# A change to a kernel

A Trainium2 kernel in raw Bass for eight cores. Each change is traced through the code before it is run; then its result is given, and at the end why.

## The inputs

The reference program's inputs, by name, type and shape, before any split over the cores:

~~~text
x: float32 [4, 512, 512]
ctx_2048: float32 [4, 512, 512]
L0_attn_Wq: float32 [512, 512]
L0_attn_bq: float32 [512]
L0_attn_Wk: float32 [512, 512]
L0_attn_bk: float32 [512]
L0_attn_Wv: float32 [512, 512]
L0_attn_bv: float32 [512]
L0_attn_Wo: float32 [512, 512]
L0_attn_bo: float32 [512]
L0_ffn_gate_w: float32 [2816, 512]
L0_ffn_down_w: float32 [512, 1408]
L0_ffn_gate_norm_w: float32 [512]
L0_ffn_down_norm_w: float32 [1408]
L1_attn_W_qkv: float32 [512, 6144]
L1_attn_conv_w: float32 [6144, 1, 4]
L1_attn_W_z: float32 [512, 2048]
L1_attn_W_b: float32 [512, 16]
L1_attn_W_a: float32 [512, 16]
L1_attn_dt_bias: float32 [16]
L1_attn_A_log: float32 [16]
L1_attn_norm_weight: float32 [128]
L1_attn_W_out: float32 [2048, 512]
L1_xattn_Wh: float32 [4, 128, 128]
L1_xattn_wg_w: float32 [512, 512]
L1_xattn_wo_w: float32 [512, 512]
L1_xattn_gn_gamma: float32 [512]
L1_xattn_gn_beta: float32 [512]
L1_ffn_Wc: float32 [1024, 512]
L1_ffn_temperature: float32 []
L1_ffn_genes: float32 [1024, 64]
L1_ffn_Wd: float32 [512, 64]
L1_ffn_Wu: float32 [512, 64]
L1_ffn_norm_w: float32 [512]
L1_ffn_scale: float32 []
~~~

## The kernel

This version passes the check below. Parts that the changes do not touch are left out, as marked.

~~~python
from contextlib import ExitStack
import numpy as np
import concourse.bass as bass
from concourse import mybir
F32 = mybir.dt.float32
BF16 = mybir.dt.bfloat16
ALU = mybir.AluOpType
ACT = mybir.ActivationFunctionType
AX = mybir.AxisListType
P = 128
CORES = 8
B, SEQ, D = 4, 512, 512
OWN = SEQ // CORES
OWN_TILES = B * OWN // P
# ... lines 15 to 23 left out
class Steps:
    def __init__(self, sem, names):
        self.sem, self.names, self.last = sem, list(names), -1
        assert len(set(self.names)) == len(self.names)
    def start(self):
        return self.sem, len(self.names)
    def step(self, name):
        self.last = (self.last + 1) % len(self.names)
        assert self.names[self.last] == name, (self.names[self.last], name)
        return self.sem, 1
    def now(self, i, name):
        return self.sem, max(i * len(self.names) + len(self.names) + self.names.index(name) + 1, 1)
    def before(self, i, name):
        return self.now(i - 1, name)
def each(name, n):
    return [f"{name}{i}" for i in range(n)]
def wide(ap, n):
    return ap.unsqueeze(2).to_broadcast([ap.shape[0], ap.shape[1], n])
# ... lines 42 to 44 left out
        def sb(name, shape, dt=F32):
            return ctx.enter_context(nc.sbuf_tensor("la_" + name, shape, dt))
# ... lines 47 to 50 left out
        x_t = [sb(f"x_t{d}", [P, KT, SEQ]) for d in range(2)]
# ... lines 52 to 58 left out
        def sem(name):
            return ctx.enter_context(nc.semaphore("la_" + name))
# ... lines 61 to 262 left out
        def sb(name, shape, dt=F32):
            return ctx.enter_context(nc.sbuf_tensor("xa_" + name, shape, dt))
# ... lines 265 to 272 left out
        def sem(name):
            return ctx.enter_context(nc.semaphore("xa_" + name))
# ... lines 275 to 278 left out
        pe_turn = Steps(sem("pe_turn"), [f"turn{j}{g}" for j, g in groups])
# ... lines 280 to 298 left out
        def has(t):
            return 0 <= t < TILES
# ... lines 301 to 323 left out
                pool.tensor_tensor(x_tok[:, t, :], x_tok[:, t, :], mixed[:, :], ALU.add).then_inc(*res_did.step("did"))
# ... lines 325 to 501 left out
                dve.tensor_tensor(mixed[:, :], mix_bank[:, :], spread[:, :], ALU.mult).then_inc(*mixed_did.step("did"))
# ... lines 503 to 581 left out
    S = 2
    with ExitStack() as ctx:
        def sb(name, shape, dt=F32):
            return ctx.enter_context(nc.sbuf_tensor("tf_" + name, shape, dt))
# ... lines 586 to 589 left out
        tanh = [sb(f"tanh{k}", [P, CHUNK]) for k in range(2)]
        h, square = [[sb(f"h{s}{d}", [P, INTER]) for s in range(S)] for d in range(2)], sb("square", [P, INTER])
# ... lines 592 to 604 left out
        def sem(name):
            return ctx.enter_context(nc.semaphore("tf_" + name))
        norms_in, ident_ready, std_did, rstd_did, shift_did = (sem(n) for n in ("norms_in", "ident_ready", "std_did", "rstd_did", "shift_did"))
        PAIRS = TILES // S
# ... lines 609 to 614 left out
        act_input, act_gate, act_output = (Steps(sem(n), names) for n, names in (
            ("act_input", both("round", "xq", "xq_t")), ("act_gate", parts("tanh")[0:5] + ["square0"] + parts("tanh")[5:] + both("square")[1:] + both("std")),
            ("act_output", ["round0", "round1", "hq0", "hq_t0", "hq1", "hq_t1"])))
        dve_input, dve_gate, dve_output = (Steps(sem(n), names) for n, names in (
            ("dve_input", [f"{n}{s}" for s in range(S) for n in ("xn", "max", "scale", "half")]),
            ("dve_gate", parts("gated", "h")),
            ("dve_output", [f"{n}{s}" for s in range(S) for n in ("max", "rms", "scale", "back")] + both("hq_t")
             + [f"{n}{s}" for s in range(S) for n in ("res", "stats", "moments", "kept")])))
        pool_input, pool_gate, pool_output = (Steps(sem(n), names) for n, names in (
            ("pool_input", both("clip")), ("pool_gate", both("hn")), ("pool_output", both("clip"))))
        block = ctx.enter_context(nc.Block())
        def has(i):
            return 0 <= i < PAIRS
# ... lines 628 to 777 left out
                def output(step, s):
                    if has(i):
                        step(i, s)
# ... lines 781 to 882 left out
                def output(step, s):
                    if has(i):
                        step(i, s)
# ... lines 886 to 911 left out
def delta_attention(nc, A, x_tok, x_own, squares, columns, psum, later):
    H, C, S, TAPS, HP = 16, TPB, 2, 4, P // 2
    PAIRS = H * B // S
    Q, K, V, Z = range(4)
    HALO = OWN + TAPS - 1
# ... lines 917 to 921 left out
    KEYS, TOKENS, VALUES, GRAMS, SCALES, HEADS = 5, 5, 4, 4, 8, 3
    SOLVED = 3
    with ExitStack() as outer:
        x_t = outer.enter_context(nc.sbuf_tensor("da_x_t", [P, KT, B, SEQ], F32))
        sum_q = outer.enter_context(nc.sbuf_tensor("da_sum_q", [P, OWN_TILES, H], F32))
        sum_o = outer.enter_context(nc.sbuf_tensor("da_sum_o", [P, OWN_TILES, H], F32))
        norm_col = outer.enter_context(nc.sbuf_tensor("da_norm_col", [P, 1], F32))
        w_out_in = outer.enter_context(nc.semaphore("da_w_out_in"))
        o_own = x_tok[:, 0:TILES // 2, :].rearrange("p t d -> p (t d)").rearrange("p (a h n) -> p a h n", a=OWN_TILES, h=H)
        n_both = [x_tok[:, TILES // 2 + d * S:TILES // 2 + (d + 1) * S, :].rearrange("p s (c n) -> p s c n", c=C) for d in range(GRAMS)]
        w_out = x_t[:, :, :, :].rearrange("p c b n -> p (c b) n")
        with ExitStack() as ctx:
            def sb(name, shape, dt=F32):
                return ctx.enter_context(nc.sbuf_tensor("da_" + name, shape, dt))
            def sem(name):
                return ctx.enter_context(nc.semaphore("da_" + name))
            def two(name, shape, dt=F32):
                return [sb(f"{name}{s}", shape, dt) for s in range(S)]
# ... lines 940 to 943 left out
            g_log, neg_decay, decay_end = (sb(n, [P, TILES, H]) for n in ("g_log", "neg_decay", "decay_end"))
            own_decay = sb("own_decay", [P, OWN_TILES, H])
# ... lines 946 to 950 left out
            sums, eps_sums, inv_sums = (sb(n, [P, S, C]) for n in ("sums", "eps_sums", "inv_sums"))
# ... lines 952 to 959 left out
            w_ba = v_tok[3][:, 0, 0, :].rearrange("p (c n) -> p c n", c=KT)
# ... lines 961 to 1003 stand in the diff
            blocks_in_did, inverses_out = sem("blocks_in_did"), sem("inverses_out")
            grams_out, u_in = ([sem(f"{n}{d}") for d in range(2)] for n in ("grams_out", "u_in"))
            block = ctx.enter_context(nc.Block())
            def blocks(ap):
                return ap.rearrange("p (c n) -> p c n", n=P)
# ... lines 1009 to 1011 left out
            def has(i):
                return 0 <= i < PAIRS
            def at(i, s):
                return i // 2, i % 2 * 2 + s
            def chunks_of(i, s, ap):
                h, b = at(i, s)
                return ap[:, b * C:(b + 1) * C, h]
# ... lines 1019 to 1021 left out
            def own_rows(s):
                return slice(s * OWN, (s + 1) * OWN)
            def keys(i, s, c):
                return k_feat[i % KEYS][:, s, c * P:(c + 1) * P]
# ... lines 1026 to 1032 left out
            def _(sp):
# ... lines 1034 to 1077 left out
                for h in range(2):
                    weights_of(h)
# ... lines 1080 to 1086 stand in the diff
                    if it % 2 == 1 and has(it - 3):
                        inverses_of(it // 2 - 1)
# ... lines 1089 to 1095 left out
                sp.wait_ge(*pe_project[1].now(PAIRS - 1, "v"))
                sp.wait_ge(*pe_query.now(H - 1, "z"))
# ... lines 1098 to 1104 stand in the diff
                    if n >= 8:
                        pe.wait_ge(*(dve_pre if n % 2 else act_pre).now(0, f"x_t{n - 8}"))
# ... lines 1107 to 1155 left out
                def turn_v(i, s):
                    pe.wait_ge(*dve_project[s].now(i, "silu_v"))
                    pe.wait_ge(*(act_turn[0].now(i, "v_tok") if s else dve_turn[1].now(i, "n_t")))
                    for c in range(C):
# ... lines 1160 to 1182 stand in the diff
                        pe.wait_ge(*dve_turned.now(i, "t"))
                        pe.wait_ge(*dve_invert[s].now(i - 1, "u_decay"))
# ... lines 1185 to 1191 left out
                def off_both(i, s, l):
# ... lines 1193 to 1200 left out
                    for left, right in pairs_of(l):
                        for c in range(C):
                            mm = pe.matmul(out[left, C * HP + c * z:C * HP + (c + 1) * z], y[s][right, c, :],
# ... lines 1204 to 1222 stand in the diff
                    pe.wait_ge(*act_scan[s].now(i, f"rest{c}"))
                    pe.matmul(first[s], k_tok[i % TOKENS][:, s, c, :], rest[s][:, :], start=True, stop=True) \
                        .then_inc(*pe_scan[s].step(f"grow{c}"))
                def recall(i, s, c):
# ... lines 1227 to 1244 stand in the diff
                    pe.wait_ge(*dve_project[0].now(2 * h + 1, "tap_v3"))
# ... lines 1246 to 1252 stand in the diff
                for it in range(PAIRS + SOLVED + 1):
                    a, n, r = it, it - SOLVED, it - SOLVED - 1
                    def products(s, which, *steps):
                        if has(a):
                            project(a, s, which, steps)
                    def scan(i, step, *args):
                        if has(i):
# ... lines 1260 to 1319 stand in the diff
                for n in range(0, TILES, 2):
                    act.wait_ge(*pe_pre.now(0, f"x_t{n}"))
# ... lines 1322 to 1353 left out
                def tanh(i, s, n, name):
                    act.wait_ge(*dve_project[s].now(i, f"tap_{name}3"))
                    act.wait_ge(*(dve_project[s].now(i, "silu_k") if n else dve_project[s].now(i - 1, "silu_v")))
                    act.activation(half_tanh[s][:, :], v_feat[s][:, :] if n else k_feat[i % KEYS][:, s, :], ACT.Tanh, scale=0.5) \
                        .then_inc(*act_project[s].step(f"tanh_{name}"))
                def turned_k(i, s):
# ... lines 1360 to 1365 stand in the diff
                    act.wait_ge(*act_root.now(i - 1, "root"))
                    for c in range(C):
# ... lines 1368 to 1376 left out
                def turned_v(i, s):
                    act.wait_ge(*pe_turn[s].now(i, "v"))
                    act.wait_ge(*dve_scan[s].now(i - VALUES, "rhs3"))
                    act.wait_ge(*act_root.now(i, "root"))
                    for c in range(C):
                        did = act.activation(v_tok[i % VALUES][:, s, c, :], turn_bank[:, c * P:(c + 1) * P], ACT.Copy,
# ... lines 1383 to 1391 stand in the diff
                    for left, right in pairs_of(l):
                        did = act.activation(y[right, :, :], invert_bank[s][right, 0:C * z].rearrange("p (c n) -> p c n", n=z),
                                             ACT.Copy, scale=-1.0)
                    did.then_inc(*act_invert[s].step(f"yt{l}"))
                def weighted(i, s, c):
# ... lines 1397 to 1400 left out
                    else:
                        act.activation(delta[s][:, :], second[s], ACT.Copy, scale=gain(i, s, c, 0)) \
# ... lines 1403 to 1434 stand in the diff
                for it in range(PAIRS + SOLVED + 1):
                    a, n, r = it, it - SOLVED, it - SOLVED - 1
                    def scan(i, step, *args):
                        if has(i):
                            for s in range(S):
# ... lines 1440 to 1490 stand in the diff
                pool.memset(t_[:, :, :, :], 0.0).then_inc(*pool_pre.step("zero_t"))
# ... lines 1492 to 1500 stand in the diff
                    pool.memset(blocks_inv[:, :, :], 0.0).then_inc(*pool_solve.step("clear"))
                    pool.wait_ge(*pool_solve.now(h, "clear"))
# ... lines 1503 to 1506 left out
                    for j in range(Z0 - 1, 0, -1):
# ... lines 1508 to 1513 left out
                            .then_inc(*pool_solve.step(f"outer{j}"))
                        pool.wait_ge(*pool_solve.now(h, f"outer{j}"))
# ... lines 1516 to 1523 stand in the diff
                for h in range(H):
# ... lines 1525 to 1530 left out
                for i in range(PAIRS - 3, PAIRS):
# ... lines 1532 to 1538 stand in the diff
                    dve.tensor_copy(x_t[:, n % KT, n // KT, :], psum[n % 8][:, :]).then_inc(*dve_pre.step(f"x_t{n}"))
# ... lines 1540 to 1574 left out
                def silu(i, s, n, name):
                    conv = v_feat[s] if n else k_feat[i % KEYS][:, s, :]
                    dve.wait_ge(*act_project[s].now(i, f"tanh_{name}"))
# ... lines 1578 to 1585 stand in the diff
                    dve.tensor_scalar(eps_sums[:, s, :], sums[:, s, :], 1e-6, None, ALU.add).then_inc(*dve_turn[s].step("eps"))
# ... lines 1587 to 1612 left out
                def double5(i, s):
# ... lines 1614 to 1616 left out
                    dve.tensor_copy(t_[right, s, :, left], new(s, right, C * z, z)).then_inc(*dve_invert[s].step("t5"))
                    for left, right in pairs_of(5):
                        did = dve.tensor_copy(inverse(i, s)[left, :, right], new(s, left, C * HP, z))
                    did.then_inc(*dve_invert[s].step("u5"))
# ... lines 1621 to 1627 stand in the diff
                    dve.wait_ge(*pe_invert[s].now(i, "uu6"))
                    left, right = pairs_of(6)[0]
                    dve.tensor_tensor(u[right, :, right], u[right, :, right], d_t[s][right, :, right], ALU.mult) \
# ... lines 1631 to 1645 stand in the diff
                    dve.wait_ge(*act_query.now(h, "tanh"))
                    dve.scalar_tensor_tensor(q_own[h % HEADS][:, :, :], q_own[h % HEADS][:, :, :], 1.0, conv_q[:, :, :],
                                             ALU.add, ALU.mult).then_inc(*dve_query.step("silu"))
# ... lines 1649 to 1655 stand in the diff
                    dve.wait_ge(*pe_scan[s].now(i, f"state_k{c}"))
                    dve.scalar_tensor_tensor(rhs[s][:, :], first[s], chunk_of(i, s, c, neg_decay), v_tok[i % VALUES][:, s, c, :],
                                             ALU.mult, ALU.add).then_inc(*dve_scan[s].step(f"rhs{c}"))
                def carry(i, s, c):
                    dve.wait_ge(*pe_scan[s].now(i, f"grow{c}"))
                    if c == 0:
                        dve.tensor_copy(state[s][:, :], first[s]).then_inc(*dve_scan[s].step("state0"))
# ... lines 1663 to 1673 stand in the diff
                    a, n, r = it, it - SOLVED, it - SOLVED - 1
                    def scan(i, step, *args):
                        if has(i):
# ... lines 1677 to 1721 stand in the diff
def delta_outputs(nc, A, x_own, gated, sum_o, sum_q, norm_col, w_out, w_out_in, squares, columns, psum, held):
    H, T = gated.shape[2], OWN_TILES
    with ExitStack() as ctx:
        def sb(name, shape, dt=F32):
            return ctx.enter_context(nc.sbuf_tensor("do_" + name, shape, dt))
        def sem(name):
            return ctx.enter_context(nc.semaphore("do_" + name))
# ... lines 1729 to 1808 left out
        def sb(name, shape):
            return ctx.enter_context(nc.sbuf_tensor("rt_" + name, shape, F32, side="right"))
# ... lines 1811 to 1816 left out
        def sem(name):
            return ctx.enter_context(nc.semaphore("rt_" + name))
# ... lines 1819 to 1835 left out
    H, T, S = D // P, OWN_TILES, B // OWN_TILES
# ... lines 1837 to 1839 left out
        def sb(name, shape, dt=F32):
            return ctx.enter_context(nc.sbuf_tensor("rt_" + name, shape, dt))
        def sem(name):
            return ctx.enter_context(nc.semaphore("rt_" + name))
        x_t, q_t, q_back = sb("x_t", [P, KT, T * P]), sb("q_t", [P, H, T * P]), sb("q_back", [P, H, T * P])
        attn, mixed_ctx = [sb(f"attn{d}", [P, TPB, OWN]) for d in range(2)], [sb(f"mixed_ctx{d}", [P, T * P]) for d in range(2)]
        gate, mixed, mixed_t, y, square = (sb(n, [P, T, D]) for n in ("gate", "mixed", "mixed_t", "y", "square"))
# ... lines 1847 to 1851 left out
        pe_score, pe_mix, pe_out = (Steps(sem(n), ["did"]) for n in ("pe_score", "pe_mix", "pe_out"))
# ... lines 1853 to 2027 left out
        def sb(name, shape):
            return ctx.enter_context(nc.sbuf_tensor("gt_" + name, shape, F32))
# ... lines 2030 to 2045 left out
    ROUNDS, S = 4, OWN_TILES
    MARK = -3.0e38
    with ExitStack() as ctx:
        def sb(name, shape, dt=F32):
            return ctx.enter_context(nc.sbuf_tensor("gf_" + name, shape, dt))
        def sem(name):
            return ctx.enter_context(nc.semaphore("gf_" + name))
        def two(name, shape):
            return [sb(f"{name}{s}", shape) for s in range(S)]
        w_c, genes, w_down, w_up, norm, scalars = (tables.w_c, tables.genes, tables.w_down, tables.w_up, tables.norm, tables.scalars)
        w_c_in, weights_in, genes_in = tables.w_c_in, tables.weights_in, tables.genes_in
        xn, x_t = two("xn", [P, D]), two("x_t", [P, KT, P])
# ... lines 2058 to 2233 left out
        def sb(name, shape, scope=ctx):
            return scope.enter_context(nc.sbuf_tensor(name, shape, F32))
# ... lines 2236 to 2271 left out
    decay = np.exp(-np.arange(SEQ, dtype=np.float32) / np.float32(SEQ)).astype(np.float32)[order]
# ... lines 2273 to 2335 left out
~~~

## The check

Each version is built for the chip and then run in the instruction-level simulator with its race detector on. The run must end, and the outputs must be finite and agree with the reference within bounds. A version can fail by a data race, a semaphore race, a deadlock, NaN or inf, wrong values, a read of memory that it has not written, or a refusal by the build. The simulator fills memory that was never written with NaN and refuses most reads of bytes that still belong to an earlier tile. The race detector takes semaphore waits and drains, with what follows from them, as order. Queue order serves between TensorE's matmuls and transposes, except in the row-tile case below; on another engine it does not order a compute instruction's write after an earlier compute instruction's read, whatever the distance. It also counts as data races, when nothing orders them, two engines on one PSUM bank and 32-partition quadrant, reads included; two matmuls from different row tiles of one tiling mode into one bank and quadrant; and two Pool instructions in which different Q7 cores both read or both write the same 16 partitions, the cores being counted from each operand's start partition. A wait on an engine's compute instruction covers its earlier compute instructions. Most reads of SBUF or PSUM bytes last written under another tensor's name are refused, padding included.

## Change 1, to the kernel above

~~~diff
--- before.py
+++ after.py
@@ -961,43 +961,51 @@
             ba_rows = v_tok[3][:, 1, :, :].rearrange("p c n -> p (c n)")
             blocks_in, blocks_inv = (sb(n, [BLOCKS, Z0, Z0]) for n in ("blocks_in", "blocks_inv"))
             outer_product = sb("outer_product", [BLOCKS, Z0 * Z0 // 4])
-            p_t = [[sb(f"p_t{s}{d}", [P, OWN]) for d in range(2)] for s in range(S)]
-            rest, delta, state, rhs, o_state = (two(n, [P, P]) for n in ("rest", "delta", "state", "rhs", "o_state"))
+            p_t = [sb(f"p_t{d}", [P, S, OWN]) for d in range(2)]
+            rest, delta, state, rhs = (two(n, [P, P]) for n in ("rest", "delta", "state", "rhs"))
+            o_state = sb("o_state", [P, P])
             conv_q, square_q = sb("conv_q", [P, B, OWN]), sb("square_q", [P, B, OWN])
             q_own = [sb(f"q_own{d}", [P, B, OWN]) for d in range(HEADS)]
             z_gate = [sb(f"z_gate{d}", [P, OWN_TILES, P]) for d in range(HEADS)]
             project_bank, turn_bank = psum[0:2], psum[2]
             invert_bank, scan_bank, side_bank = psum[3:5], psum[5:7], psum[7]
             first, second = ([bank[:, n * P:(n + 1) * P] for bank in scan_bank] for n in range(2))
+            within, recalled, scores = (side_bank[:, n * P:(n + 1) * P] for n in range(3))
+            norm_sums = side_bank[:, 3 * P:3 * P + OWN_TILES]
+            query_bank = project_bank[0]
             once_in, w_in = sem("once_in"), [sem(f"w_in{d}") for d in range(2)]
             pe_pre = Steps(sem("pe_pre"), each("x_t", TILES) + ["ba", "turn_ba", "sums"])
             act_pre = Steps(sem("act_pre"), ["ident_b", "notyet_b"] + each("x_t", TILES)[0::2] + ["neg_a", "ba_rows", "tanh", "abs", "exp", "log", "decay", "to_end", "end"])
             dve_pre = Steps(sem("dve_pre"), each("x_t", TILES)[1::2] + ["own", "neg_a", "g_in", "beta", "g_sum", "g_log", "neg_decay", "beta_rest"])
-            own_in, own_decay_in = sem("own_in"), sem("own_decay_in")
+            own_in = sem("own_in")
             def staged(engine, stage, names):
                 return [Steps(sem(f"{engine}_{stage}{s}"), names) for s in range(S)]
             pe_project, pe_turn = staged("pe", "project", ["k", "v"]), staged("pe", "turn", ["k", "gram", "v"])
             pe_invert = staged("pe", "invert", ["yt5", "uu5", "yt6", "uu6"])
-            pe_side = staged("pe", "side", ["decay", "qk"])
+            pe_side = Steps(sem("pe_side"), each("decay", S))
+            pe_scores = Steps(sem("pe_scores"), ["qk"])
             pe_scan = staged("pe", "scan", ["w0", "grow0", "state_k1", "w1", "grow1", "state_k2", "w2", "grow2",
-                                            "state_k3", "w3", "within", "state_q"])
-            pe_query = Steps(sem("pe_query"), ["q", "z"])
-            pe_norm_q, dve_norm_q = Steps(sem("pe_norm_q"), ["sums"]), Steps(sem("dve_norm_q"), ["sums"])
+                                            "state_k3", "w3"])
+            pe_out = Steps(sem("pe_out"), ["out"])
+            pe_query = Steps(sem("pe_query"), ["q", "z", "norms"])
             act_project = staged("act", "project", ["tap_k", "tanh_k", "tap_v", "tanh_v"])
             act_turn = staged("act", "turn", ["k_tok", "sums", "v_tok"])
             act_root = Steps(sem("act_root"), ["root"])
             act_invert = staged("act", "invert", ["yt5", "yt6"])
-            act_side = staged("act", "side", ["decay"])
-            act_scan = staged("act", "scan", ["rest0", "rest1", "rest2", "delta", "o_state"])
+            act_side = Steps(sem("act_side"), each("decay", S))
+            act_scan = staged("act", "scan", ["rest0", "rest1", "rest2", "delta"])
             act_query = Steps(sem("act_query"), ["tap", "tanh", "square", "tanh_z"])
-            act_output = Steps(sem("act_output"), ["square"])
+            act_output = Steps(sem("act_output"), ["o_state"])
+            act_squared = Steps(sem("act_squared"), ["square"])
             dve_project = staged("dve", "project", [f"tap_{n}{k}" if k else f"silu_{n}" for n in "kv" for k in (1, 2, 3, 0)])
             dve_turn = staged("dve", "turn", ["eps", "inv", "scales", "n_t"])
             dve_turned = Steps(sem("dve_turned"), ["t"])
-            dve_invert = staged("dve", "invert", ["t5", "u5", "u_left", "u_right", "u_decay", "p_t"])
-            dve_scan = staged("dve", "scan", ["state0", "rhs1", "state1", "rhs2", "state2", "rhs3", "o"])
-            dve_query = Steps(sem("dve_query"), ["tap1", "tap2", "tap3", "silu", "z_gate"])
-            pool_decay = staged("pool", "decay", ["gm"])
+            dve_invert = staged("dve", "invert", ["t5", "u5", "u_left", "u_right", "u_decay"])
+            dve_scores = Steps(sem("dve_scores"), ["p_t"])
+            dve_output = Steps(sem("dve_output"), ["o"])
+            dve_scan = staged("dve", "scan", ["state0", "rhs1", "state1", "rhs2", "state2", "rhs3"])
+            dve_query = Steps(sem("dve_query"), ["tap1", "tap2", "tap3", "silu", "z_gate", "norms"])
+            pool_decay = Steps(sem("pool_decay"), each("gm", S))
             pool_pre = Steps(sem("pool_pre"), ["zero0", "zero1", "zero_t"])
             pool_output = Steps(sem("pool_output"), ["gated"])
             pool_solve = Steps(sem("pool_solve"), ["clear", "eye"] + [f"{n}{j}" for j in range(Z0 - 1, 0, -1) for n in ("outer", "row")])
@@ -1080,7 +1088,7 @@
                 sp.wait_ge(*act_pre.now(0, "decay"))
                 for b in range(B):
                     sp.dma_start(own_decay[own_rows(b % S), b // S, :], decay[P - OWN:P, b * C + C - 1, :]) \
-                        .then_inc(own_decay_in, 16)
+                        .then_inc(own_in, 16)
                 for it in range(PAIRS + 2):
                     if it % 2 == 0 and 2 <= it // 2 + 1 < H:
                         weights_of(it // 2 + 1)
@@ -1098,7 +1106,7 @@
                 sp.dma_start(w_out, A["w_out"].rearrange("(h p) n -> p h n", p=P)).then_inc(w_out_in, 16)
             @block.tensor
             def _(pe):
-                for e in (pe_pre, *pe_project, *pe_turn, *pe_invert, *pe_side, *pe_scan, pe_query, pe_norm_q):
+                for e in (pe_pre, *pe_project, *pe_turn, *pe_invert, pe_side, pe_scores, *pe_scan, pe_out, pe_query):
                     pe.sem_inc(*e.start())
                 for n in range(TILES):
                     b, c = divmod(n, KT)
@@ -1160,23 +1168,24 @@
                         mm = pe.transpose(turn_bank[:, c * P:(c + 1) * P], v_feat[s][:, c * P:(c + 1) * P], ident)
                     mm.then_inc(*pe_turn[s].step("v"))
                 def norms(h):
-                    pe.wait_ge(*dve_invert[1].now(2 * h + 1 - SOLVED, "p_t"))
                     pe.wait_ge(*act_query.now(h, "square"))
                     for t in range(OWN_TILES):
-                        mm = pe.matmul(side_bank[:, t:t + 1], square_q[:, t * S:(t + 1) * S, :].rearrange("p b n -> p (b n)"),
+                        mm = pe.matmul(norm_sums[:, t:t + 1], square_q[:, t * S:(t + 1) * S, :].rearrange("p b n -> p (b n)"),
                                        squares[:, C_ONES, 0:1], start=True, stop=True)
-                    mm.then_inc(*pe_norm_q.step("sums"))
+                    mm.then_inc(*pe_query.step("norms"))
                 def decays(i, s):
-                    pe.wait_ge(*pool_decay[s].now(i, "gm"))
+                    pe.wait_ge(*pool_decay.now(i, f"gm{s}"))
                     if s:
-                        pe.wait_ge(*act_side[0].now(i, "decay"))
+                        pe.wait_ge(*act_side.now(i, "decay0"))
                     else:
-                        pe.wait_ge(*dve_invert[1].now(i - 1, "p_t"))
-                        pe.wait_ge(*dve_norm_q.now(min((i + SOLVED) // 2, H) - 1, "sums"))
+                        pe.wait_ge(*act_side.now(i - 1, "decay1"))
+                        pe.wait_ge(*dve_output.now(i - 2, "o"))
+                        pe.wait_ge(*dve_scores.now(i - 1, "p_t"))
+                        pe.wait_ge(*dve_query.now(min((i + SOLVED) // 2, H) - 1, "norms"))
                     pe.matmul(side_bank[:, :], squares[:, C_AFTER, :], gm[s][:, :, :].rearrange("p c n -> p (c n)"),
                               start=True, stop=False)
                     pe.matmul(side_bank[:, C * P - OWN:C * P], ident_b[:, :], notyet_b[:, P - OWN:P], start=False, stop=True) \
-                        .then_inc(*pe_side[s].step("decay"))
+                        .then_inc(*pe_side.step(f"decay{s}"))
                 def off_left(i, s, l):
                     out, z = invert_bank[s], 2 ** l
                     if l == 5:
@@ -1204,19 +1213,19 @@
                                            u[right, c, right], start=True, stop=True)
                     mm.then_inc(*pe_invert[s].step(f"uu{l}"))
                 def queries(i):
-                    pe.wait_ge(*act_side[1].now(i, "decay"))
+                    pe.wait_ge(*act_side.now(i, "decay1"))
                     pe.wait_ge(*dve_query.now(i // 2, "silu"))
                     for s in range(S):
                         h, b = at(i, s)
-                        pe.matmul(side_bank[:, s * OWN:(s + 1) * OWN], keys(i, s, C - 1), q_own[h % HEADS][:, b, :],
-                                  start=True, stop=True).then_inc(*pe_side[s].step("qk"))
+                        mm = pe.matmul(scores[:, own_rows(s)], keys(i, s, C - 1), q_own[h % HEADS][:, b, :], start=True, stop=True)
+                    mm.then_inc(*pe_scores.step("qk"))
                 def weigh(i, s, c):
                     if c:
                         pe.wait_ge(*dve_scan[s].now(i, f"rhs{c}"))
                     else:
                         pe.wait_ge(*dve_invert[s].now(i, "u_decay"))
                         pe.wait_ge(*act_turn[s].now(i, "v_tok"))
-                        pe.wait_ge(*dve_scan[s].now(i - 1, "o"))
+                        pe.wait_ge(*act_scan[s].now(i - 1, "delta"))
                     pe.matmul(second[s], inverse(i, s)[:, c, :], rhs[s][:, :] if c else v_tok[i % VALUES][:, s, 0, :],
                               start=True, stop=True).then_inc(*pe_scan[s].step(f"w{c}"))
                 def grow(i, s, c):
@@ -1227,18 +1236,20 @@
                     pe.wait_ge(*dve_scan[s].now(i, f"state{c - 1}"))
                     pe.matmul(first[s], keys(i, s, c), state[s][:, :], start=True, stop=True) \
                         .then_inc(*pe_scan[s].step(f"state_k{c}"))
-                def outputs(i, s):
-                    h, b = at(i, s)
-                    pe.wait_ge(*act_scan[s].now(i, "delta"))
-                    pe.wait_ge(*dve_invert[s].now(i, "p_t"))
-                    pe.matmul(first[s][own_rows(s), :], p_t[s][i % 2][:, :], delta[s][:, :], start=True, stop=True) \
-                        .then_inc(*pe_scan[s].step("within"))
-                    pe.matmul(second[s][own_rows(s), :], q_own[h % HEADS][:, b, :], state[s][:, :], start=True, stop=True) \
-                        .then_inc(*pe_scan[s].step("state_q"))
+                def outputs(i):
+                    pe.wait_ge(*act_side.now(min(i + 1, PAIRS - 1), "decay1"))
+                    pe.wait_ge(*dve_scores.now(i, "p_t"))
+                    pe.wait_ge(*dve_output.now(i - 1, "o"))
+                    for s in range(S):
+                        h, b = at(i, s)
+                        pe.wait_ge(*act_scan[s].now(i, "delta"))
+                        pe.matmul(within[own_rows(s), :], p_t[i % 2][:, s, :], delta[s][:, :], start=True, stop=True)
+                        mm = pe.matmul(recalled[own_rows(s), :], q_own[h % HEADS][:, b, :], state[s][:, :], start=True, stop=True)
+                    mm.then_inc(*pe_out.step("out"))
                 def own_queries(h):
                     pe.wait_ge(*dve_project[0].now(2 * h, "tap_v3"))
                     for c in range(KT):
-                        mm = pe.matmul(project_bank[0][:, 0:B * HALO].rearrange("p (b n) -> p b n", b=B), weights[h % 2][:, c, Q, :],
+                        mm = pe.matmul(query_bank[:, 0:B * HALO].rearrange("p (b n) -> p b n", b=B), weights[h % 2][:, c, Q, :],
                                        x_t[:, c, :, SEQ - HALO:SEQ], start=c == 0, stop=c == KT - 1)
                     mm.then_inc(*pe_query.step("q"))
                 def own_gates(h):
@@ -1246,7 +1257,7 @@
                     for t in range(OWN_TILES):
                         for c in range(KT):
                             for k in range(S):
-                                mm = pe.matmul(project_bank[0][own_rows(k), t * P:(t + 1) * P], x_t[:, c, t * S + k, SEQ - OWN:SEQ],
+                                mm = pe.matmul(query_bank[own_rows(k), t * P:(t + 1) * P], x_t[:, c, t * S + k, SEQ - OWN:SEQ],
                                                weights[h % 2][:, c, Z, :], start=c == 0, stop=c == KT - 1)
                     mm.then_inc(*pe_query.step("z"))
                 gates_and_decays()
@@ -1260,60 +1271,62 @@
                             for s in range(S):
                                 step(i, s, *args)
                     if it == SOLVED:
-                        pe.wait_ge(own_decay_in, 16 * B)
+                        pe.wait_ge(own_in, 32 * B)
+                    products(0, 0, 0, 1)
                     scan(r, weigh, 0)
-                    products(0, 0, 0, 1)
-                    if has(a - 1):
-                        turn_v(a - 1, 1)
+                    products(0, 0, 2, 3)
                     scan(r, grow, 0)
-                    products(0, 0, 2, 3)
                     if it == 0:
                         decay_sums()
                         pe.wait_ge(*act_pre.now(0, "end"))
+                    products(1, 0, 0, 1)
                     scan(r, recall, 1)
-                    products(1, 0, 0, 1)
+                    products(1, 0, 2, 3)
                     scan(r, weigh, 1)
-                    products(1, 0, 2, 3)
+                    if has(a - 1):
+                        turn_v(a - 1, 1)
+                    if has(n):
+                        decays(n, 0)
                     scan(r, grow, 1)
                     if has(a):
                         turn_k(a, 0)
+                    products(0, 1, 0, 1)
                     scan(r, recall, 2)
-                    products(0, 1, 0, 1)
-                    if has(n):
-                        decays(n, 0)
                     if has(a):
                         gram(a, 0)
+                    scan(n, off_left, 5)
                     scan(r, weigh, 2)
-                    scan(n, off_left, 5)
                     products(0, 1, 2, 3)
                     scan(r, grow, 2)
+                    scan(n, off_both, 5)
                     if has(a):
                         turn_k(a, 1)
-                    scan(n, off_both, 5)
+                    scan(r, recall, 3)
                     if has(n):
                         decays(n, 1)
                     products(1, 1, 0, 1)
-                    scan(r, recall, 3)
+                    scan(r, weigh, 3)
                     if has(a):
                         gram(a, 1)
                     scan(n, off_left, 6)
-                    scan(r, weigh, 3)
-                    products(1, 1, 2, 3)
-                    scan(n, off_both, 6)
                     if has(a):
-                        turn_v(a, 0)
                         if a % 2 == 0:
                             own_queries(a // 2)
                         else:
                             own_gates(a // 2)
-                    scan(r, outputs)
+                    scan(n, off_both, 6)
+                    products(1, 1, 2, 3)
+                    if has(r):
+                        outputs(r)
+                    if has(a) and a % 2 == 1:
+                        norms(a // 2)
                     if has(n):
                         queries(n)
-                    if has(a) and a % 2 == 1:
-                        norms(a // 2)
+                    if has(a):
+                        turn_v(a, 0)
             @block.scalar
             def _(act):
-                for e in (act_pre, *act_project, *act_turn, act_root, *act_invert, *act_side, *act_scan, act_query, act_output):
+                for e in (act_pre, *act_project, *act_turn, act_root, *act_invert, act_side, *act_scan, act_query, act_output, act_squared):
                     act.sem_inc(*e.start())
                 act.activation(ident_b[:, :], squares[:, C_IDENT, :], ACT.Copy).then_inc(*act_pre.step("ident_b"))
                 act.activation(notyet_b[:, :], squares[:, C_NOTYET, :], ACT.Copy).then_inc(*act_pre.step("notyet_b"))
@@ -1360,6 +1373,7 @@
                     act.wait_ge(*pe_turn[s].now(i, "k"))
                     act.wait_ge(*pe_scan[s].now(i - TOKENS, "grow2"))
                     act.activation(k_tok[i % TOKENS][:, s, :, :], blocks(turn_bank[:, :]), ACT.Copy).then_inc(*act_turn[s].step("k_tok"))
+                def key_sums(i, s):
                     act.wait_ge(*act_turn[s].now(i, "k_tok"))
                     act.wait_ge(*(act_turn[0].now(i, "sums") if s else act_turn[1].now(i - 1, "sums")))
                     act.wait_ge(*dve_turn[s].now(i - 1, "eps"))
@@ -1383,9 +1397,9 @@
                                              scale=root[i % 2][:, s, c:c + 1])
                     did.then_inc(*act_turn[s].step("v_tok"))
                 def expo(i, s):
-                    act.wait_ge(*pe_side[s].now(i, "decay"))
-                    act.wait_ge(*dve_invert[s].now(i - 1, "p_t"))
-                    act.activation(d_t[s][:, :, :], blocks(side_bank[:, :]), ACT.Exp).then_inc(*act_side[s].step("decay"))
+                    act.wait_ge(*pe_side.now(i, f"decay{s}"))
+                    act.wait_ge(*dve_scores.now(i - 1, "p_t"))
+                    act.activation(d_t[s][:, :, :], blocks(side_bank[:, :]), ACT.Exp).then_inc(*act_side.step(f"decay{s}"))
                 def off_left(i, s, l):
                     act.wait_ge(*pe_invert[s].now(i, f"yt{l}"))
                     z, y = 2 ** l, (y32 if l == 5 else y64)[s]
@@ -1403,32 +1417,33 @@
                             .then_inc(*act_scan[s].step("delta"))
                 def tap_q(h):
                     act.wait_ge(*pe_query.now(h, "q"))
-                    act.activation(conv_q[:, :, :], project_bank[0][:, 0:B * HALO].rearrange("p (b n) -> p b n", b=B)[:, :, 3:HALO],
+                    act.activation(conv_q[:, :, :], query_bank[:, 0:B * HALO].rearrange("p (b n) -> p b n", b=B)[:, :, 3:HALO],
                                    ACT.Copy, scale=taps[:, h, Q * TAPS + 3:Q * TAPS + 4]).then_inc(*act_query.step("tap"))
                 def query_ends(h):
                     act.wait_ge(*dve_query.now(h, "tap3"))
-                    act.wait_ge(*pe_scan[1].now(2 * (h - HEADS) + 1, "state_q"))
+                    act.wait_ge(*pe_out.now(2 * (h - HEADS) + 1, "out"))
                     act.activation(q_own[h % HEADS][:, :, :], conv_q[:, :, :], ACT.Tanh, scale=0.5).then_inc(*act_query.step("tanh"))
                 def query_squares(h):
                     act.wait_ge(*dve_query.now(h, "silu"))
-                    act.wait_ge(*pe_norm_q.now(h - 1, "sums"))
+                    act.wait_ge(*pe_query.now(h - 1, "norms"))
                     act.activation(square_q[:, :, :], q_own[h % HEADS][:, :, :], ACT.Square).then_inc(*act_query.step("square"))
                 def tanh_z(h):
                     act.wait_ge(*pe_query.now(h, "z"))
                     act.wait_ge(*pool_output.now(2 * (h - HEADS) + 1, "gated"))
-                    act.activation(z_gate[h % HEADS][:, :, :], project_bank[0][:, 0:OWN_TILES * P].rearrange("p (t n) -> p t n", t=OWN_TILES),
+                    act.activation(z_gate[h % HEADS][:, :, :], query_bank[:, 0:OWN_TILES * P].rearrange("p (t n) -> p t n", t=OWN_TILES),
                                    ACT.Tanh, scale=0.5).then_inc(*act_query.step("tanh_z"))
-                def from_state(i, s):
-                    h, b = at(i, s)
-                    act.wait_ge(*pe_scan[s].now(i, "state_q"))
-                    act.wait_ge(*dve_scan[s].now(i - 1, "o"))
-                    act.activation(o_state[s][own_rows(s), :], second[s][own_rows(s), :], ACT.Copy,
-                                   scale=own_decay[own_rows(s), b // S, h:h + 1]).then_inc(*act_scan[s].step("o_state"))
+                def from_state(i):
+                    h, b = at(i, 0)
+                    act.wait_ge(*pe_out.now(i, "out"))
+                    act.wait_ge(*pe_scores.now(min(i + 1, PAIRS - 1), "qk"))
+                    act.wait_ge(*dve_output.now(i - 1, "o"))
+                    act.activation(o_state[:, :], recalled, ACT.Copy, scale=own_decay[:, b // S, h:h + 1]) \
+                        .then_inc(*act_output.step("o_state"))
                 def squared_output(i):
                     act.wait_ge(*pool_output.now(i, "gated"))
-                    act.wait_ge(*act_output.now(i - 1, "square"))
+                    act.wait_ge(*act_squared.now(i - 1, "square"))
                     act.activation(squared_o[:, :], o_own[:, i % 2, i // 2, :], ACT.Square,
-                                   accum_out=sum_o[:, i % 2, i // 2:i // 2 + 1]).then_inc(*act_output.step("square"))
+                                   accum_out=sum_o[:, i % 2, i // 2:i // 2 + 1]).then_inc(*act_squared.step("square"))
                 act.wait_ge(own_in, 16 * B)
                 gates_and_decays()
                 decay_sums()
@@ -1440,51 +1455,56 @@
                                 step(i, s, *args)
                     if it == SOLVED:
                         act.wait_ge(*dve_pre.now(0, "beta_rest"))
-                        act.wait_ge(own_decay_in, 16 * B)
+                        act.wait_ge(own_in, 32 * B)
                     scan(r, weighted, 0)
+                    if has(a):
+                        tap(a, 0, 0, "k")
+                        tanh(a, 0, 0, "k")
+                        tap(a, 1, 0, "k")
+                    scan(r, weighted, 1)
                     if has(a - 1):
                         turned_v(a - 1, 1)
                     if has(a):
-                        tap(a, 0, 0, "k")
-                        tanh(a, 0, 0, "k")
-                    scan(r, weighted, 1)
-                    if has(a):
-                        tap(a, 1, 0, "k")
                         turned_k(a, 0)
                         tanh(a, 1, 0, "k")
+                        key_sums(a, 0)
+                    scan(r, weighted, 2)
+                    scan(n, off_left, 5)
                     if has(n):
                         expo(n, 0)
-                    scan(r, weighted, 2)
-                    scan(n, off_left, 5)
                     if has(a):
                         tap(a, 0, 1, "v")
                         turned_k(a, 1)
-                        tanh(a, 0, 1, "v")
+                        key_sums(a, 1)
                     if has(n):
                         expo(n, 1)
+                    scan(r, weighted, 3)
                     if has(a):
+                        tanh(a, 0, 1, "v")
                         roots(a)
                     scan(n, off_left, 6)
-                    scan(r, weighted, 3)
                     if has(a):
-                        tap(a, 1, 1, "v")
-                        turned_v(a, 0)
                         if a % 2 == 0:
                             tap_q(a // 2)
                         else:
                             tanh_z(a // 2)
+                        tap(a, 1, 1, "v")
+                        if a % 2 == 0:
+                            query_ends(a // 2)
+                    if has(r):
+                        from_state(r)
+                    if has(a):
                         tanh(a, 1, 1, "v")
-                    scan(r, from_state)
-                    if has(a) and a % 2 == 0:
-                        query_ends(a // 2)
-                        query_squares(a // 2)
+                        turned_v(a, 0)
+                        if a % 2 == 0:
+                            query_squares(a // 2)
                     if has(r - 2):
                         squared_output(r - 2)
                 squared_output(PAIRS - 2)
                 squared_output(PAIRS - 1)
             @block.gpsimd
             def _(pool):
-                for e in (pool_pre, pool_solve, pool_output, *pool_decay):
+                for e in (pool_pre, pool_solve, pool_output, pool_decay):
                     pool.sem_inc(*e.start())
                 for d in range(2):
                     pool.memset(u_both[d][:, :, :, :], 0.0).then_inc(*pool_pre.step(f"zero{d}"))
@@ -1492,9 +1512,9 @@
                 pool.wait_ge(*dve_pre.now(0, "g_log"))
                 def decays(i):
                     for s in range(S):
-                        pool.wait_ge(*pe_side[s].now(i - 1, "decay"))
+                        pool.wait_ge(*pe_side.now(i - 1, f"decay{s}"))
                         pool.tensor_tensor(gm[s][:, :, :], squares[:, C_UPTO, :].unsqueeze(1).to_broadcast([P, C, P]),
-                                           wide(chunks_of(i, s, g_log), P), ALU.mult).then_inc(*pool_decay[s].step("gm"))
+                                           wide(chunks_of(i, s, g_log), P), ALU.mult).then_inc(*pool_decay.step(f"gm{s}"))
                 def solve(h):
                     if h:
                         pool.wait_ge(inverses_out, 16 * h)
@@ -1516,8 +1536,7 @@
                         pool.tensor_tensor(blocks_inv[:, 0:j, j:Z0], blocks_inv[:, 0:j, j:Z0], product, ALU.subtract) \
                             .then_inc(*pool_solve.step(f"row{j}"))
                 def gated_output(i):
-                    for s in range(S):
-                        pool.wait_ge(*dve_scan[s].now(i, "o"))
+                    pool.wait_ge(*dve_output.now(i, "o"))
                     pool.wait_ge(*dve_query.now(i // 2, "z_gate"))
                     o, z = o_own[:, i % 2, i // 2, :], z_gate[i // 2 % HEADS][:, i % 2, :]
                     pool.tensor_tensor(o, o, z, ALU.mult).then_inc(*pool_output.step("gated"))
@@ -1532,7 +1551,7 @@
                     gated_output(i)
             @block.vector
             def _(dve):
-                for e in (dve_pre, *dve_project, *dve_turn, dve_turned, *dve_invert, *dve_scan, dve_query, dve_norm_q):
+                for e in (dve_pre, *dve_project, *dve_turn, dve_turned, *dve_invert, dve_scores, *dve_scan, dve_output, dve_query):
                     dve.sem_inc(*e.start())
                 for n in range(1, TILES, 2):
                     dve.wait_ge(*pe_pre.now(0, f"x_t{n}"))
@@ -1578,8 +1597,8 @@
                     dve.scalar_tensor_tensor(conv[:, :], half_tanh[s][:, :], 1.0, conv[:, :], ALU.add, ALU.mult) \
                         .then_inc(*dve_project[s].step(f"silu_{name}"))
                 def query_norms(h):
-                    dve.wait_ge(*pe_norm_q.now(h, "sums"))
-                    dve.tensor_copy(sum_q[:, :, h], side_bank[:, 0:OWN_TILES]).then_inc(*dve_norm_q.step("sums"))
+                    dve.wait_ge(*pe_query.now(h, "norms"))
+                    dve.tensor_copy(sum_q[:, :, h], norm_sums).then_inc(*dve_query.step("norms"))
                 def scaled_gram(i, s):
                     h, b = at(i, s)
                     dve.wait_ge(*act_turn[s].now(i, "sums"))
@@ -1621,7 +1640,7 @@
                 def decayed_left(i, s):
                     u = inverse(i, s)
                     dve.wait_ge(*dve_invert[s].now(i, "u5"))
-                    dve.wait_ge(*act_side[s].now(i, "decay"))
+                    dve.wait_ge(*act_side.now(i, f"decay{s}"))
                     dve.tensor_tensor(u[:, :, 0:HP], u[:, :, 0:HP], d_t[s][:, :, 0:HP], ALU.mult).then_inc(*dve_invert[s].step("u_left"))
                 def double6(i, s):
                     u = inverse(i, s)
@@ -1631,15 +1650,18 @@
                         .then_inc(*dve_invert[s].step("u_right"))
                     dve.tensor_tensor(u[left, :, right], new(s, left, C * HP, HP), d_t[s][left, :, right], ALU.mult) \
                         .then_inc(*dve_invert[s].step("u_decay"))
-                def end_invert(i, s):
-                    dve.wait_ge(*pe_side[1].now(i, "qk"))
-                    dve.wait_ge(*pe_scan[s].now(i - 2, "within"))
-                    dve.tensor_tensor(p_t[s][i % 2][:, :], side_bank[:, s * OWN:(s + 1) * OWN], d_t[s][:, C - 1, P - OWN:P], ALU.mult) \
-                        .then_inc(*dve_invert[s].step("p_t"))
+                def end_invert(i):
+                    dve.wait_ge(*pe_scores.now(i, "qk"))
+                    dve.wait_ge(*pe_out.now(i - 2, "out"))
+                    dve.wait_ge(*act_output.now(i - 1, "o_state"))
+                    dve.wait_ge(*act_side.now(i, "decay1"))
+                    for s in range(S):
+                        did = dve.tensor_tensor(p_t[i % 2][:, s, :], scores[:, own_rows(s)], d_t[s][:, C - 1, P - OWN:P], ALU.mult)
+                    did.then_inc(*dve_scores.step("p_t"))
                 def taps_q(h):
                     for k in (1, 2, 3):
                         dve.wait_ge(*(act_query.now(h, "tap") if k == 1 else dve_query.now(h, f"tap{k - 1}")))
-                        dve.scalar_tensor_tensor(conv_q[:, :, :], project_bank[0][:, 0:B * HALO].rearrange("p (b n) -> p b n", b=B)
+                        dve.scalar_tensor_tensor(conv_q[:, :, :], query_bank[:, 0:B * HALO].rearrange("p (b n) -> p b n", b=B)
                                                  [:, :, 3 - k:HALO - k], taps[:, h, Q * TAPS + 3 - k:Q * TAPS + 4 - k],
                                                  conv_q[:, :, :], ALU.mult, ALU.add).then_inc(*dve_query.step(f"tap{k}"))
                 def silu_q(h):
@@ -1649,7 +1671,7 @@
                 def gates(h):
                     z = z_gate[h % HEADS]
                     dve.wait_ge(*act_query.now(h, "tanh_z"))
-                    dve.scalar_tensor_tensor(z[:, :, :], z[:, :, :], 1.0, project_bank[0][:, 0:OWN_TILES * P]
+                    dve.scalar_tensor_tensor(z[:, :, :], z[:, :, :], 1.0, query_bank[:, 0:OWN_TILES * P]
                                              .rearrange("p (t n) -> p t n", t=OWN_TILES), ALU.add, ALU.mult) \
                         .then_inc(*dve_query.step("z_gate"))
                 def remain(i, s, c):
@@ -1663,11 +1685,9 @@
                     else:
                         dve.scalar_tensor_tensor(state[s][:, :], state[s][:, :], chunk_of(i, s, c, decay_end), first[s],
                                                  ALU.mult, ALU.add).then_inc(*dve_scan[s].step(f"state{c}"))
-                def output(i, s):
-                    h, b = at(i, s)
-                    dve.wait_ge(*act_scan[s].now(i, "o_state"))
-                    dve.tensor_tensor(o_own[own_rows(s), b // S, h, :], first[s][own_rows(s), :], o_state[s][own_rows(s), :],
-                                      ALU.add).then_inc(*dve_scan[s].step("o"))
+                def output(i):
+                    dve.wait_ge(*act_output.now(i, "o_state"))
+                    dve.tensor_tensor(o_own[:, i % 2, i // 2, :], within, o_state[:, :], ALU.add).then_inc(*dve_output.step("o"))
                 gates_and_decays()
                 decay_sums()
                 for it in range(PAIRS + SOLVED + 1):
@@ -1677,45 +1697,44 @@
                             for s in range(S):
                                 step(i, s, *args)
                     scan(r, carry, 0)
+                    if has(a):
+                        conv_taps(a, 0, 0, "k")
                     scan(r, remain, 1)
                     if has(a):
-                        conv_taps(a, 0, 0, "k")
                         silu(a, 0, 0, "k")
+                        conv_taps(a, 1, 0, "k")
                     scan(r, carry, 1)
-                    if has(a):
-                        conv_taps(a, 1, 0, "k")
-                    scan(r, remain, 2)
                     if has(n):
                         turned_inverse(n)
+                    scan(r, remain, 2)
                     if has(a):
                         silu(a, 1, 0, "k")
                         scaled_gram(a, 0)
                     scan(r, carry, 2)
-                    if has(a):
-                        conv_taps(a, 0, 1, "v")
                     scan(n, double5)
                     scan(r, remain, 3)
                     if has(a):
+                        conv_taps(a, 0, 1, "v")
+                    scan(n, decayed_left)
+                    if has(a):
                         scaled_gram(a, 1)
                         silu(a, 0, 1, "v")
-                    scan(n, decayed_left)
-                    if has(a):
-                        conv_taps(a, 1, 1, "v")
-                    scan(n, double6)
-                    if has(a):
                         if a % 2 == 0:
                             taps_q(a // 2)
                         else:
                             gates(a // 2)
-                    scan(r, output)
+                    scan(n, double6)
                     if has(a):
-                        silu(a, 1, 1, "v")
-                    scan(n, end_invert)
-                    if has(a):
+                        conv_taps(a, 1, 1, "v")
                         if a % 2 == 0:
                             silu_q(a // 2)
-                        else:
-                            query_norms(a // 2)
+                        silu(a, 1, 1, "v")
+                    if has(r):
+                        output(r)
+                    if has(n):
+                        end_invert(n)
+                    if has(a) and a % 2 == 1:
+                        query_norms(a // 2)
         held = RetentionTables(nc, later, A)
         delta_outputs(nc, A, x_own, o_own, sum_o, sum_q, norm_col, w_out, w_out_in, squares, columns, psum, held)
     return held
~~~

### Trace

1. Inventory, in diff order.
 - Declarations: `p_t` becomes two `[P, S, OWN]` buffers and `o_state` one `[P, P]`. psum[7] is split into `within` (columns 0-127), `recalled` (128-255), `scores` (256-383) and `norm_sums` (384-385). `query_bank` is psum[0]. `own_decay_in` merges into `own_in`; several `Steps` are merged or renamed.
 - SP: the decay DMAs increment `own_in`.
 - PE: `norms`, `decays`, `queries`, `weigh`, `outputs` and the loop order.
 - ACT: `key_sums` is split off; `expo`, `from_state` and the order change.
 - Pool: semaphores in `decays` and `gated_output`.
 - DVE: `query_norms`, `end_invert`, `output` and the order.

2. `own_in`. Can the first wait be met by the wrong DMAs? ACT does `wait_ge(own_in, 16 * B)`, 64, before `gates_and_decays()`. SP issues the decay DMAs only after `act_pre.now(0, "decay")`, later on ACT. The first 64 have therefore arrived before any second-group increment. The later waits want `32 * B` = 128, the full total. Other waiters in left-out lines are not visible.

3. Step lists.
 - `pe_query` is q, z, norms. Even trips issue q; odd trips issue `own_gates`, then `norms`. The order matches.
 - `dve_query` has taps and silu on even trips, z_gate and norms on odd ones.
 - `act_query` has tap, tanh, square on even trips, tanh_z on odd.
 - `pe_side`, `act_side` and `pool_decay` alternate s=0, s=1.
 - `act_turn[1]` has v_tok(a-1) before k_tok(a). No assertion fires in the printed code.

4. Indexing. PAIRS = 16*4/2 = 32. For i=5: h=2, b=2 and 3, so `b // S` = 1 = `i % 2` and h = `i // 2`. The old halves `own_rows(s)` are the two partition halves of the new `o_own[:, i % 2, i // 2, :]`. `own_decay[:, b // S, h:h + 1]` holds both halves, because the DMA uses `own_rows(b % S)`. Values agree.

5. Side bank, PE writes in a middle trip, it=11: a=11, n=8, r=7.
 - `decays(8,0)` waits decay1(7), o(6), p_t(7) and norms min(11//2,16)-1 = 4. The previous trip had `outputs(6)` and `queries(7)`; the last norms was at a=9, h=4. o(6) follows o_state(6), so all old readers are done.
 - `decays(8,1)` waits decay0(8), the only reader since then.
 - `outputs(7)` waits decay1(8), p_t(7) and o(6).
 - Then `norms(5)` and `queries(8)`.
 At it=12, `decays(9,0)` waits norms 12//2-1 = 5, which covers `query_norms(5)`.

6. Can ACT read `recalled` while PE runs `norms(5)` or `queries(8)`? `norms` waits only for square. But `from_state(7)` waits out(7) and qk(8), and `queries(8)` is the last PE write to the bank in the trip. ACT therefore reads after it. DVE `output(7)` waits o_state(7). `end_invert(8)` waits qk(8), o_state(7) and decay1(8). `query_norms(5)` stands behind those waits on DVE. The next PE write waits for DVE.
 ACT against DVE: `expo(9,0)` needs decay0(9), which already waited for o(7), p_t(8) and norms(5). The three engines take strict turns on the bank.

7. First trips. At it=1 there is only `norms(0)`; `query_norms(0)` is waited for by `decays(0,0)` at it=3, since (0+3)//2-1 = 0. At it=3 there is no `outputs`, so what holds `norms(1)` behind `expo(0,1)`? square(1) was issued at it=2 and gives nothing. `off_both(0, s, 6)` comes before `norms(1)` on PE and reads `y[s]`, which ACT's `off_left(0, s, 6)` writes with step yt6, later on ACT than `expo(0,1)`. A wait on yt6 covers the expo. That wait sits in left-out lines of `off_both`; the printed read of `y` needs it. DVE's `query_norms(1)` follows `end_invert(0)`, which waits qk(0).

8. Last trips. it=34: n=31, r=30; `from_state(30)` waits qk(31), issued this trip. it=35: r=31; min gives decay1(31) and qk(31), both past, and PE writes nothing after `outputs(31)`. Closed without a cycle.

9. Does any `start=True` destroy neighbours? Per the Trainium skill's PSUM page, `first_mm` clears bits over a bank and quadrants, not data. Each of these products is one matmul, so no open group is cut; the decay pair is consecutive on PE. `outputs` uses all 128 rows with column halves, hence no two row tiles.

10. Scan bank. `weigh(i, s, 0)` now waits delta(i-1) instead of o. The last DVE read of `first` is rhs3, waited for by `weigh` 3; the last ACT read of `second` is delta. Both are finished. `state` is rewritten by `carry(i,0)` after grow0(i), which follows `outputs(i-1)` on PE. `delta` is rewritten only once w3(i) exists, again after the old `outputs`.

11. Buffer reuse.
 - `p_t[i % 2]` waits out(i-2).
 - `o_state` waits o(i-1).
 - `d_t` waits p_t(i-1).
 - `q_own[h % 3]` waits out(2h-5); the last `queries` on that head, n=2h-5, is earlier on PE. ACT's own old read of it feeds norms(h-3) through square, and PE reaches that out later.
 - `square_q` waits norms(h-1).

12. Reordered trip, it=10: a deadlock?
 - PE `turn_v(9,1)` needs v_tok(9,0), the previous trip's end on ACT. ACT `turned_v(9,1)` follows `weighted(·,1)`, whose w1 precedes that turn on PE.
 - `own_queries(5)` needs tap_v3(10); DVE reaches it after double5 and rhs3, from earlier PE steps.
 - ACT `turned_v(10,0)` needs, through PE's `turn_v(10,0)`, DVE's second `scaled_gram`, after `decayed_left`, which needs `expo(7,1)`, earlier on ACT. `gram(10,1)` comes after `weigh` 3, whose rhs3 is earlier on DVE.
 - DVE `silu_q` needs `query_ends`, placed before `from_state`.
 - `from_state(6)` needs qk(7), and `queries(7)` needs silu(3), long done.
 - `silu(a,1,1,"v")` waits a tanh behind `from_state`, which needs only PE steps that do not want that silu.
 No cycle appears.

13. Query bank. `own_queries` waits tap_v3, the last reader of project_bank[0]; tap_q, then the DVE taps follow. The release before the next `project` is left out, and its place relative to `own_queries` is unchanged.

14. Operands. `output` and `end_invert` take one PSUM and one SBUF input; Pool touches only SBUF. All of `o_state` is written before `output` reads it. The new layouts fit, and `o_state` halves.

15. Pool. `gated_output(i)` waits o(i), which now needs qk(i+1) and so gm(i+1). The loop order is left out, but the tail of three (29, 30, 31) leaves 29 outputs for 16 heads, which fits outputs that trail the decays by more than one pair.

16. Weighing. No fault is met in printed lines. The riskiest access is ACT's read of `recalled` in a bank shared with norms and scores; `act.wait_ge(*pe_scores.now(min(i + 1, PAIRS - 1), "qk"))` closes it. Remaining doubt lies in left-out waits, at it=3 and in Pool's order. The forecast is a pass.

Verdict before the run: it passes the check (chance of passing: 80 in 100).

### Result

The version passed the check. It also gave the right result on a Trainium2 chip.

## Why change 1 passed

A near version deadlocked:

~~~text
DeadlockException: Deadlock detected!
simulate(): machine quiescent with 5 timeline(s) still parked — deadlock:
  Core 0: PE is stuck at I-13980 (EventSemaphore, just after kernel.py:1229): da_act_side (Sem189) is 66 and must be >= 68. Everything found on this core that adds to it has run; ACT I-17469 (Activation, kernel.py:1402) is the last in program order.
  Core 0: SP is stuck at I-23735 (EventSemaphore, just before kernel.py:1842): barrier_Pool_Activation_PE_DVE_SP_release (Sem97) is 0 and must be >= 1. PL I-23738 (EventSemaphore) would add 4, but comes 6 instructions after I-19808, where PL is stuck; 3 more instructions would add to it.
[cut]
~~~

From that version to this one:

~~~diff
--- before.py
+++ after.py
@@ -1238,5 +1238,5 @@
                         .then_inc(*pe_scan[s].step(f"state_k{c}"))
                 def outputs(i):
-                    pe.wait_ge(*act_side.now(i + 1, "decay1"))
+                    pe.wait_ge(*act_side.now(min(i + 1, PAIRS - 1), "decay1"))
                     pe.wait_ge(*dve_scores.now(i, "p_t"))
                     pe.wait_ge(*dve_output.now(i - 1, "o"))
~~~

The weakest place is psum[7], where `within`, `recalled`, `scores` and `norm_sums` share the bank that `expo` reads whole. In a middle trip PE issues `decays(n, 1)` with n = r + 1, and later `outputs(r)` writes the same bank. ACT may still be reading it in `expo(n, 1)`; the printed wait for `delta` inside `outputs`, a step that ACT issues after that `expo`, covers it before the first write, and a left-out wait for yt6 in `off_both`, as step 7 supposes, would also cover it. The wait for `decay1` of pair i + 1 at the head of `outputs` orders the two in any case. The PSUM page and the check's statement give the rule: two engines may not be on one bank and quadrant at once, reads included.

The last trip has no pair i + 1. `act_side` has two names, so `now(i, "decay1")` is 2i + 4. It starts at 2 and gains 2 per pair, so after 32 pairs it stays at 66. The near version's `outputs(31)` asked for pair 32, which is 68. Its message says exactly that: `da_act_side` is 66 and must be at least 68, with every adder run. `min(i + 1, PAIRS - 1)` asks for pair 31, which is 66 and is met.

After that, `from_state(i)` waits for `qk` of the next pair, DVE's `output(i)` waits for `o_state`, and `decays(i, 0)` waits for `decay1(i - 1)`, `o(i - 2)`, `p_t(i - 1)` and the norms. PE, ACT and DVE thus take turns. A version without the `decay1` wait was not run.

The trace in hindsight. Steps 5, 6 and 8 decided it. Step 8 took the last trip and found that min gives decay1(31), though it did not compute the 68 that an unclamped wait would ask for.

Step 12 is false in one clause: `from_state` "needs only PE steps". It also waits for `dve_output.now(i - 1, "o")`, which is o(5) at it=10. That is set in the previous trip, so no cycle follows.

Step 7 rested on a left-out wait in `off_both`, step 13 on the left-out release before `project`, and step 15 guessed Pool's order from a count of 29. For the simulated program, the pass settles these: no race or deadlock was reported.

To carry over. When a wait names the next pair's step (i + 1) in a software-pipelined loop, compute its target for the last pair and compare it with the semaphore's final count; when several results share a PSUM bank, follow each engine's reads and writes through a middle trip too.
